# A change to a kernel

A Trainium2 kernel in Tile for eight cores. Each change is traced through the code before it is run; then its result is given, and at the end why.

## The inputs

From the reference program:

~~~python
kernel_name = 'mk_prb_d1_jaxref_r4_54702a'
~~~

The reference program's inputs, by name, type and shape, before any split over the cores:

~~~text
L0_attn_x: bfloat16 [2, 1024, 512]
L0_attn_wq: bfloat16 [512, 512]
L0_attn_bq: bfloat16 [512]
L0_attn_wk: bfloat16 [512, 512]
L0_attn_bk: bfloat16 [512]
L0_attn_wv: bfloat16 [512, 512]
L0_attn_bv: bfloat16 [512]
L0_attn_wo: bfloat16 [512, 512]
L0_attn_bo: bfloat16 [512]
L0_ffn_W_router: bfloat16 [512, 8]
L0_ffn_W_gate: bfloat16 [512, 1376]
L0_ffn_W_up: bfloat16 [512, 1376]
L0_ffn_W_down: bfloat16 [1376, 512]
L0_ffn_sA_gate: bfloat16 [512, 8]
L0_ffn_sB_gate: bfloat16 [8, 1376]
L0_ffn_sA_up: bfloat16 [512, 8]
L0_ffn_sB_up: bfloat16 [8, 1376]
L0_ffn_sA_down: bfloat16 [1376, 8]
L0_ffn_sB_down: bfloat16 [8, 512]
L0_ffn_A_gate: bfloat16 [8, 512, 8]
L0_ffn_B_gate: bfloat16 [8, 8, 1376]
L0_ffn_A_up: bfloat16 [8, 512, 8]
L0_ffn_B_up: bfloat16 [8, 8, 1376]
L0_ffn_A_down: bfloat16 [8, 1376, 8]
L0_ffn_B_down: bfloat16 [8, 8, 512]
L0_ffn_expert_bias: bfloat16 [8]
~~~

## The kernel

This version passes the check below.

~~~python
import concourse.bass as bass
import concourse.tile as tile
from concourse import mybir
from concourse.masks import make_identity
from concourse.libnrt import (
    PhysicalAddress,
    get_dma_mask_from_physical,
    logical_to_physical_core_id,
)
BF = mybir.dt.bfloat16
F32 = mybir.dt.float32
ALU = mybir.AluOpType
ACTF = mybir.ActivationFunctionType
AX = mybir.AxisListType
D = 512
H = 16
DFF = 1376
FM = 1280
FT = DFF - FM
BLK = [(0, 256, 2), (256, 512, 4), (768, 608, 4)]
TILES = [(b, slice(j, 128 * n, n), 128) for b, (_, _, n) in enumerate(BLK) for j in range(n)] + [(2, slice(512, 608), FT)]
NT = len(TILES)
OFF = [0, 2, 6]
PAIRS = [(0, 1), (2, 3), (4, 5), (6, 7), (8, 9), (10,)]
T = 2
E8 = 8
def input_shard_spec():
    sq = (("core_a", "core_b"), "hbm")
    return {
        "L0_attn_x": ("core_a", ("core_b", "hbm"), None),
        "L0_attn_wq": sq,
        "L0_attn_wk": sq,
        "L0_attn_wv": sq,
        "L0_attn_wo": sq,
    }
def kernel(tc, ins, outs):
    nc = tc.nc
    a = lambda n: ins["L0_attn_" + n]
    f = lambda n: ins["L0_ffn_" + n]
    out = outs[0]
    groups = [list(range(8))]
    with (
        tc.tile_pool(name="w", bufs=1) as wp,
        tc.tile_pool(name="s", bufs=1) as sp,
        tc.tile_pool(name="tmp", bufs=2) as tp,
        tc.tile_pool(name="ps", bufs=1, space=bass.MemoryType.PSUM) as pp,
    ):
        def bank(shape, dtype, tag, bufs):
            return pp.tile(shape, dtype, tag=tag, name=tag, bufs=bufs)
        def cols(k):
            return slice(256 * (k // 2) + k % 2, 256 * (k // 2) + 256, 2)
        with tc.manual_schedule():
            body(nc, tc, wp, sp, tp, bank, cols, a, f, out, groups)
def body(nc, tc, wp, sp, tp, bank, cols, a, f, out, groups):
    ones = sp.tile([128, 256], BF, name="ones")
    nc.vector.memset(ones[:], 1.0)
    ident = sp.tile([128, 128], BF, name="ident")
    make_identity(nc, ident[:])
    eps = sp.tile([128, 1], F32, name="eps")
    nc.vector.memset(eps[:], 1e-5)
    expo = sp.tile([128, 1], F32, name="expo")
    sd = sp.tile([128, T], F32, name="sd")
    mask = sp.tile([128, 128], BF, name="mask")
    nc.vector.memset(mask[:], 0.0)
    for q in range(4):
        nc.vector.memset(mask[32 * q : 32 * q + 32, 32 * q : 32 * q + 32], 1.0)
    wsel = sp.tile([128, T, 9], F32, name="wsel")
    nc.vector.memset(wsel[:, :, 0:1], 0.125)
    lans = sp.tile([128, T, 4, 32], BF, name="lans")
    nc.vector.memset(lans[:], 0.0)
    pid = nc.vector.partition_id()
    va_sb = sp.tile([128, T, 4, 130], BF, name="va_sb")
    nc.vector.memset(va_sb[:, :, :, 128:130], 1.0)
    x_sb = sp.tile([128, T, D], BF, name="x_sb")
    x_v = a("x")[:, :, :].rearrange("b (p t) d -> p (b t) d", t=T)
    nc.sync.dma_start(out=x_sb[:, 0, :], in_=x_v[:, 0, :])
    nc.scalar.dma_start(out=x_sb[:, 1, :], in_=x_v[:, 1, :])
    nc.scalar.activation(expo[:], eps[:], ACTF.Sqrt)
    ws_sb = wp.tile([128, 4, 256], BF, name="ws_sb")
    def load_ws(i):
        nc.sync.dma_start(out=ws_sb[:, i, :], in_=a(("wk", "wv", "wq", "wo")[i])[:, :])
    def load_row(name):
        t = wp.tile([1, D], BF, name=name + "_row")
        nc.gpsimd.dma_start(out=t[:], in_=a(name)[:].rearrange("(o c) -> o c", o=1))
        return t
    A_raw = wp.tile([128, 18, 4, 8], BF, name="A_raw")
    def load_a(i, nm):
        for h in range(2):
            nc.sync.dma_start(
                out=A_raw[:, 8 * i : 8 * i + 8, 2 * h : 2 * h + 2, :].rearrange("p e k r -> p e (k r)"),
                in_=f("A_" + nm)[:, 256 * h : 256 * h + 256, :].rearrange("e (p k) r -> p e (k r)", k=2),
            )
        nc.sync.dma_start(
            out=A_raw[:, 16 + i, :, :].rearrange("p (h k) r -> p h (k r)", h=2),
            in_=f("sA_" + nm)[:, :].rearrange("(h p k) r -> p h (k r)", h=2, k=2),
        )
    W_sb = {}
    for nm in ("gate", "up"):
        W_sb[nm] = [wp.tile([128, 4, c], BF, name=f"W_{nm}{b}") for b, (_, c, _) in enumerate(BLK)]
    def load_w(b, nm, eng):
        base, c, _ = BLK[b]
        for h in range(2):
            eng.dma_start(
                out=W_sb[nm][b][:, 2 * h : 2 * h + 2, :],
                in_=f("W_" + nm)[256 * h : 256 * h + 256, base : base + c].rearrange("(p k) f -> p k f", k=2),
            )
    Bx = wp.tile([128, DFF], BF, name="Bx")
    Bs = wp.tile([128, DFF], BF, name="Bs")
    load_ws(0)
    load_ws(1)
    load_w(0, "up", nc.gpsimd)
    load_w(0, "gate", nc.sync)
    load_ws(2)
    eb_sb = wp.tile([128, E8], BF, name="eb_sb")
    wall = [wp.tile([128, 8, 256], BF, name=f"wall{i}") for i in range(4)]
    first = tc.collective(replica_groups=groups, shared_outs=[w[:] for w in wall[0:3]], sems=3)
    cc = first.__enter__()
    wr_sb = wp.tile([128, 4, E8], BF, name="wr_sb")
    nc.gpsimd.dma_start(
        out=wr_sb[:].rearrange("p (h k) e -> p h (k e)", h=2),
        in_=f("W_router")[:, :].rearrange("(h p k) e -> p h (k e)", h=2, k=2),
    )
    bk_row = load_row("bk")
    cc.wait_entry_barrier(synchronizes=[w[:] for w in wall[0:3]])
    load_ws(3)
    nc.sync.dma_start(out=eb_sb[:], in_=f("expert_bias")[:].rearrange("(o c) -> o c", o=1).to_broadcast([128, E8]))
    warm = bank([128, 256], F32, "g", 2)
    for i in range(10):
        nc.tensor.matmul(warm[:], lhsT=ones[:, 0:128], rhs=ones[:], start=True, stop=True)
    st = sp.tile([128, T, 6], F32, name="st")
    mv = sp.tile([128, T, 2], F32, name="mv")
    rstd = sp.tile([128, T], F32, name="rstd")
    nrstd = sp.tile([128, T], F32, name="nrstd")
    nmean = sp.tile([128, T], F32, name="nmean")
    xn = sp.tile([128, T, D], BF, name="xn")
    xT = sp.tile([128, 4, T, 128], BF, name="xT")
    xnT = sp.tile([128, 4, T, 128], BF, name="xnT")
    def transpose_x(src, t, tag):
        ps = bank([128, 4, 128], BF, tag, 2)
        for k in range(4):
            nc.tensor.transpose(ps[:, k, :], src[:, t, cols(k)], ident[:])
        return ps
    wsT = [wp.tile([128, 2, 128], BF, name=f"wsT{i}") for i in range(4)]
    def transpose_ws(i):
        ps = bank([128, 2, 128], BF, "tr", 2)
        for kk in range(2):
            nc.tensor.transpose(ps[:, kk, :], ws_sb[:, i, kk::2], ident[:])
        return ps
    def share(cc, i, sem):
        return cc.remote_dma_broadcast_einops(
            wall[i][:], wsT[i][:].rearrange("p k c -> p (k c)"), remote_sem=sem, repeat="R p c -> S p R c"
        )
    wv4 = [w[:].rearrange("p (j h) (k c) -> p j h k c", h=2, k=2) for w in wall]
    def sq_rhs(i, k):
        return wv4[i][:, :, k // 2, k % 2, :]
    def sq_lhsT(i, k, j):
        return wv4[i][:, j, k // 2, k % 2, :]
    for t in range(T):
        nc.vector.bn_stats(st[:, t, :], x_sb[:, t, :])
        nc.vector.bn_aggr(mv[:, t, :], st[:, t, :])
    def xn_of(t):
        nc.vector.reciprocal(rstd[:, t : t + 1], sd[:, t : t + 1])
        nc.vector.tensor_scalar(
            xn[:, t, :], x_sb[:, t, :], mv[:, t, 0:1], rstd[:, t : t + 1], ALU.subtract, ALU.mult
        )
    nc.scalar.activation(sd[:, 0:1], mv[:, 0, 1:2], ACTF.Sqrt, bias=eps[:])
    def gu_bank(nm):
        return bank([128, 2, 256], F32, "g" if nm == "gate" else "u", 2)
    def gu_mm(nm, i, ps, s_, first):
        for jx, j in enumerate(PAIRS[i]):
            b, cs_, rows = TILES[j]
            for k in range(4):
                nc.tensor.matmul(
                    ps[0:rows, jx, s_],
                    lhsT=W_sb[nm][b][:, k, cs_],
                    rhs=xnT[:, k, :, :].rearrange("p t c -> p (t c)")[:, s_],
                    start=(first and jx == 0 and k == 0),
                    stop=False,
                )
    def gu_main(nm, i):
        ps = gu_bank(nm)
        gu_mm(nm, i, ps, slice(0, 256), True)
        return ps
    H0, H1 = slice(0, 128), slice(128, 256)
    xps = [transpose_x(x_sb, 0, "misc")]
    wps = transpose_ws(0)
    nc.scalar.copy(wsT[0][:], wps[:])
    nc.scalar.activation(sd[:, 1:2], mv[:, 1, 1:2], ACTF.Sqrt, bias=eps[:])
    xn_of(0)
    xn_of(1)
    xps.append(transpose_x(x_sb, 1, "misc"))
    wps = transpose_ws(1)
    nc.scalar.copy(wsT[1][:], wps[:])
    ps = transpose_x(xn, 0, "u")
    nc.scalar.copy(xnT[:, :, 0, :], ps[:])
    wps = transpose_ws(2)
    nc.scalar.copy(wsT[2][:], wps[:])
    G, U = {}, {}
    U[0] = gu_bank("up")
    gu_mm("up", 0, U[0], H0, True)
    ps = transpose_x(xn, 1, "tr")
    nc.vector.tensor_copy(xnT[:, :, 1, :], ps[:])
    nc.scalar.copy(xT[:, :, 0, :], xps[0][:])
    nc.vector.tensor_copy(xT[:, :, 1, :], xps[1][:])
    nc.scalar.activation(expo[:], eps[:], ACTF.Exp)
    G[0] = gu_bank("gate")
    gu_mm("gate", 0, G[0], H0, True)
    gu_mm("up", 0, U[0], H1, False)
    rl = bank([128, 3, E8], F32, "misc", 2)
    for k in range(4):
        nc.tensor.matmul(rl[:, 2, :], lhsT=ones[:, 0:128], rhs=wr_sb[:, k, :], start=(k == 0), stop=(k == 3))
    for t in range(T):
        for k in range(4):
            nc.tensor.matmul(rl[:, t, :], lhsT=xT[:, k, t, :], rhs=wr_sb[:, k, :], start=(k == 0), stop=(k == 3))
    gu_mm("gate", 0, G[0], H1, False)
    incs = [share(cc, i, cc.sems[i]) for i in range(2)]
    bq_sb = wp.tile([128, 4], BF, name="bq_sb")
    with nc.allow_non_contiguous_dma(reason="bias column"):
        nc.gpsimd.dma_start(out=bq_sb[:], in_=a("bq")[:].rearrange("(j p) -> p j", p=128))
    incs.append(share(cc, 2, cc.sems[2]))
    nc.gpsimd.memset(A_raw[0:1, 0, 0, 0:1], 0.0)
    load_a(0, "gate")
    load_a(1, "up")
    for i in range(3):
        cc.wait_inc(cc.sems[i], incs[i], acquire=[wall[i][:]])
    first.__exit__(None, None, None)
    load_w(1, "gate", nc.sync)
    load_w(1, "up", nc.sync)
    for i, nm in enumerate(("gate", "up")):
        nc.sync.dma_start(out=Bx[64 * i : 64 * i + 64, :], in_=f("B_" + nm)[:, :, :].rearrange("e r f -> (e r) f"))
        for q in range(2):
            r0 = 64 * i + 32 * q
            nc.sync.dma_start(out=Bs[r0 : r0 + 8, :], in_=f("sB_" + nm)[:, :])
    load_w(2, "gate", nc.sync)
    load_w(2, "up", nc.sync)
    bv_c = wp.tile([128, 4, 32], BF, name="bv_c")
    for q in range(4):
        src = a("bv")[:].rearrange("(o j q e) -> o q j e", o=1, q=4, e=32)[:, q, :, :]
        nc.sync.dma_start(out=bv_c[32 * q : 32 * q + 32, :, :], in_=src.to_broadcast([32, 4, 32]))
    nc.vector.tensor_scalar(nmean[:], mv[:, :, 0], -1.0, None, ALU.mult)
    nc.vector.tensor_scalar(nrstd[:], rstd[:], -1.0, None, ALU.mult)
    cs = sp.tile([128, E8], F32, name="cs")
    nc.vector.tensor_copy(cs[:], rl[:, 2, :])
    lg = sp.tile([128, T, E8], F32, name="lg")
    ex = sp.tile([128, T, E8], F32, name="ex")
    for t in range(T):
        nc.vector.scalar_tensor_tensor(lg[:, t, :], cs[:], nmean[:, t : t + 1], rl[:, t, :], ALU.mult, ALU.add)
    for t in range(T):
        nc.vector.tensor_scalar(lg[:, t, :], lg[:, t, :], nrstd[:, t : t + 1], 80.0, ALU.mult, ALU.min)
    nc.scalar.activation(ex[:], lg[:], ACTF.Exp)
    sc = sp.tile([128, T, E8], F32, name="sc")
    nc.vector.tensor_scalar(ex[:], ex[:], 1.0, None, ALU.add)
    nc.vector.reciprocal(sc[:], ex[:])
    bi = sp.tile([128, T, E8], F32, name="bi")
    nc.vector.tensor_tensor(bi[:], sc[:], eb_sb[:].unsqueeze(1).to_broadcast([128, T, E8]), ALU.add)
    m8 = sp.tile([128, T, 8], F32, name="m8")
    rp = sp.tile([128, T, 8], F32, name="rp")
    for t in range(T):
        nc.vector.max(m8[:, t, :], bi[:, t, :])
    nc.vector.memset(m8[:, :, 2:8], -3.0e38)
    for t in range(T):
        nc.vector.match_replace(rp[:, t, :], m8[:, t, :], bi[:, t, :], 3.0e38)
    sel = sp.tile([128, T, E8], F32, name="sel")
    nc.vector.tensor_tensor(sel[:], rp[:], bi[:], ALU.not_equal)
    nc.vector.tensor_tensor(sel[:], sel[:], sc[:], ALU.mult)
    sm = sp.tile([128, T], F32, name="sm")
    nc.vector.tensor_reduce(sm[:], sel[:], AX.X, ALU.add)
    nc.vector.tensor_scalar(sm[:], sm[:], 1e-8, 8.0, ALU.add, ALU.mult)
    rs = sp.tile([128, T], F32, name="rs")
    nc.vector.reciprocal(rs[:], sm[:])
    nc.vector.tensor_tensor(
        wsel[:, :, 1:9], sel[:], rs[:].unsqueeze(2).to_broadcast([128, T, E8]), ALU.mult
    )
    wps = transpose_ws(3)
    nc.scalar.copy(wsT[3][:], wps[:])
    kk_sb = sp.tile([128, T, D], BF, name="kk_sb")
    kps = []
    for t in range(T):
        kp = bank([128, D], F32, "g" if t == 0 else "tr", 2)
        nc.tensor.matmul(kp[:], lhsT=ones[0:1, 0:128], rhs=bk_row[:], start=True, stop=False)
        kps.append(kp)
    for t in range(T):
        kp = kps[t]
        for k in range(4):
            nc.tensor.matmul(kp[:], lhsT=xnT[:, k, t, :], rhs=sq_rhs(0, k), start=False, stop=(k == 3))
        r = tp.tile([128, D], F32, name="kr")
        e = tp.tile([128, D], F32, name="ke")
        nc.scalar.activation(r[:], kp[:], ACTF.Relu, scale=-1.0)
        nc.scalar.activation(e[:], r[:], ACTF.Exp, scale=-1.0)
        nc.vector.scalar_tensor_tensor(kk_sb[:, t, :], kp[:], 1.0, e[:], ALU.add, ALU.max)
    for t in range(T):
        vp = bank([128, 4, 128], F32, "u" if t == 0 else "misc", 2)
        for k in range(4):
            nc.tensor.matmul(vp[:], lhsT=xnT[:, k, t, :], rhs=sq_rhs(1, k), start=(k == 0), stop=(k == 3))
        nc.scalar.copy(va_sb[:, t, :, 0:128], vp[:])
    bqn = sp.tile([128, 4], F32, name="bqn")
    bqp = sp.tile([128, 4], F32, name="bqp")
    nc.vector.tensor_scalar(bqn[:], bq_sb[:], -1.0, None, ALU.mult)
    nc.vector.tensor_scalar(bqp[:], bq_sb[:], 1.0, None, ALU.add)
    qT = sp.tile([128, 4, T * 128], BF, name="qT")
    def q_mm(jj):
        qp = bank([128, 2, 256], F32, "tr", 2)
        for j in range(2):
            jb = jj * 2 + j
            for k in range(4):
                nc.tensor.matmul(
                    qp[:, j, :], lhsT=sq_lhsT(2, k, jb), rhs=xnT[:, k, :, :], start=(k == 0), stop=(k == 3)
                )
        return qp
    def q_elu(jj, qp):
        r = tp.tile([128, 2, 256], F32, name="kr")
        e = tp.tile([128, 2, 256], F32, name="ke")
        for j in range(2):
            nc.scalar.activation(r[:, j, :], qp[:, j, :], ACTF.Relu, scale=-1.0, bias=bqn[:, 2 * jj + j : 2 * jj + j + 1])
        nc.scalar.activation(e[:], r[:], ACTF.Exp, scale=-1.0)
        for j in range(2):
            jb = jj * 2 + j
            nc.vector.scalar_tensor_tensor(
                qT[:, jb, :], qp[:, j, :], bqp[:, jb : jb + 1], e[:, j, :], ALU.add, ALU.max
            )
    kv_my = sp.tile([128, 4, 33], BF, name="kv_my")
    kv_all = sp.tile([128, 8, 4 * 33], BF, name="kv_all")
    DB = BLK + [(FM, FT, 1)]
    wd_sb = [wp.tile([min(128, c), n, D], BF, name=f"wd{b}") for b, (_, c, n) in enumerate(DB)]
    q0 = q_mm(0)
    lap = bank([128, T, 144], F32, "misc", 2)
    for t in range(T):
        for k in range(4):
            nc.tensor.matmul(
                lap[:, t, :], lhsT=xnT[:, k, t, :], rhs=A_raw[:, :, k, :], start=(t == 0 and k == 0), stop=(t == 1 and k == 3)
            )
    lan = sp.tile([128, T, 128], BF, name="lan")
    for t in range(T):
        nc.vector.tensor_tensor(
            lan[:, t, :].rearrange("p (g e r) -> p g e r", g=2, e=8),
            lap[:, t, 0:128].rearrange("p (g e r) -> p g e r", g=2, e=8),
            wsel[:, t, 1:9].unsqueeze(1).unsqueeze(3).to_broadcast([128, 2, 8, 8]),
            ALU.mult,
        )
        nc.scalar.activation(
            lans[:, t, :, 0:8].rearrange("p (g a) r -> p g a r", g=2),
            lap[:, t, 128:144].rearrange("p (g r) -> p g r", g=2).unsqueeze(2).to_broadcast([128, 2, 2, 8]),
            ACTF.Copy,
            scale=0.125,
        )
    for jj in range(2):
        kvp = bank([128, 2, 130], F32, "misc", 2)
        for j in range(2):
            jb = jj * 2 + j
            for t in range(T):
                nc.tensor.matmul(
                    kvp[:, j, :],
                    lhsT=kk_sb[:, t, jb * 128 : jb * 128 + 128],
                    rhs=va_sb[:, t, jb, :],
                    start=(t == 0),
                    stop=(t == T - 1),
                )
        copy = nc.vector.tensor_copy if jj == 0 else nc.scalar.copy
        for q in range(4):
            s = slice(32 * q, 32 * q + 32)
            copy(kv_my[s, 2 * jj : 2 * jj + 2, 0:32], kvp[s, :, 32 * q : 32 * q + 32])
        copy(kv_my[:, 2 * jj : 2 * jj + 2, 32:33], kvp[:, :, 128:129])
    q_elu(0, q0)
    G[1] = gu_main("gate", 1)
    lat = bank([128, 2, T, 128], BF, "tr", 2)
    for t in range(T):
        nc.tensor.transpose(lat[:, 0, t, :], lan[:, t, :], ident[:])
        nc.tensor.transpose(lat[:, 1, t, :], lans[:, t, :, :].rearrange("p g r -> p (g r)"), ident[:])
    la = sp.tile([128, 2, 256], BF, name="la")
    nc.vector.tensor_copy(la[:].rearrange("p i c -> p (i c)"), lat[:].rearrange("p i t c -> p (i t c)"))
    U[1] = gu_main("up", 1)
    hT = [sp.tile([128, 2, 256], BF, name=f"hT{i}") for i in range(len(PAIRS))]
    def bcols(t, j):
        b, cs_, _ = TILES[j]
        return t[:, slice(BLK[b][0] + cs_.start, BLK[b][0] + cs_.stop, cs_.step)]
    def lora(ia, ib):
        for i in (ia, ib):
            for jx, j in enumerate(PAIRS[i]):
                rows = TILES[j][2]
                for ps, r0 in ((G[i], 0), (U[i], 64)):
                    nc.tensor.matmul(
                        ps[0:rows, jx, :],
                        lhsT=bcols(Bx, j)[r0 : r0 + 64, :],
                        rhs=la[r0 : r0 + 64, 0, :],
                        start=False,
                        stop=False,
                    )
        for jx in range(2):
            for q, i in enumerate((ia, ib)):
                if jx < len(PAIRS[i]):
                    j = PAIRS[i][jx]
                    rows = TILES[j][2]
                    for ps, r0 in ((G[i], 32 * q), (U[i], 64 + 32 * q)):
                        nc.tensor.matmul(
                            ps[0:rows, jx, :],
                            lhsT=bcols(Bs, j)[r0 : r0 + 8, :],
                            rhs=la[r0 : r0 + 8, 1, :],
                            start=False,
                            stop=(jx == len(PAIRS[i]) - 1),
                        )
    def act(ia, ib):
        S = {}
        for i in (ia, ib):
            n, rows = len(PAIRS[i]), TILES[PAIRS[i][0]][2]
            th = tp.tile([128, 2, 256], F32, name="th")
            S[i] = (n, rows, th)
            nc.scalar.activation(th[0:rows, 0:n, :], G[i][0:rows, 0:n, :], ACTF.Tanh, scale=0.5)
            nc.vector.scalar_tensor_tensor(
                th[0:rows, 0:n, :], th[0:rows, 0:n, :], 1.0, G[i][0:rows, 0:n, :], ALU.add, ALU.mult
            )
        for i in (ia, ib):
            n, rows, th = S[i]
            nc.vector.scalar_tensor_tensor(
                hT[i][0:rows, 0:n, :], th[0:rows, 0:n, :], 0.5, U[i][0:rows, 0:n, :], ALU.mult, ALU.mult
            )
    lora(0, 1)
    q1 = q_mm(1)
    act(0, 1)
    q_elu(1, q1)
    with tc.collective(replica_groups=groups, shared_outs=[wall[3][:], kv_all[:]], sems=2) as cc:
        inckv = cc.remote_dma_broadcast_einops(
            kv_all[:], kv_my[:].rearrange("p j e -> p (j e)"), remote_sem=cc.sems[0], repeat="R p c -> S p R c"
        )
        cc.wait_inc(cc.sems[0], inckv, acquire=[kv_all[:]])
        inco = share(cc, 3, cc.sems[1])
        for b in (1, 2, 3):
            nc.gpsimd.memset(wd_sb[b][0:1, 0, 0:1], 0.0)
        cc.wait_inc(cc.sems[1], inco, acquire=[wall[3][:]])
    for b, (base, c, n) in enumerate(DB):
        p = min(128, c)
        rows = slice(base, base + p * n)
        nc.sync.dma_start(out=wd_sb[b][:], in_=f("W_down")[rows, :].rearrange("(p j) d -> p j d", j=n))
    Ad_sb = []
    Bd_sb = wp.tile([72, D], BF, name="Bd_sb")
    with nc.allow_non_contiguous_dma(reason="narrow factors"):
        for b, (base, c, n) in enumerate(DB):
            p = min(128, c)
            rows = slice(base, base + p * n)
            t = wp.tile([p, 9, n, 8], BF, name=f"Ad{b}")
            nc.sync.dma_start(out=t[:, 0, :, :], in_=f("sA_down")[rows, :].rearrange("(p j) r -> p j r", j=n))
            nc.sync.dma_start(out=t[:, 1:9, :, :], in_=f("A_down")[:, rows, :].rearrange("e (p j) r -> p e j r", j=n))
            Ad_sb.append(t)
    nc.sync.dma_start(out=Bd_sb[0:8, :], in_=f("sB_down")[:, :])
    nc.sync.dma_start(out=Bd_sb[8:72, :], in_=f("B_down")[:, :, :].rearrange("e r d -> (e r) d"))
    bo_b = wp.tile([128, D], BF, name="bo_b")
    nc.sync.dma_start(out=bo_b[:], in_=a("bo")[:].rearrange("(o c) -> o c", o=1).to_broadcast([128, D]))
    kvs = sp.tile([128, 4, 33], F32, name="kvs")
    base = (pid // 4) * 4
    nc.vector.tensor_reduce(
        kvs[:], kv_all[:, bass.ds(base, 4), :].rearrange("p r (j e) -> p j e r", j=4), AX.X, ALU.add
    )
    kvk = sp.tile([128, 4, 132], BF, name="kvk")
    kvf = sp.tile([128, 4, 32], F32, name="kvf")
    nc.vector.tensor_tensor(kvf[:], bv_c[:], kvs[:, :, 32:33].to_broadcast([128, 4, 32]), ALU.mult)
    nc.vector.tensor_tensor(kvf[:], kvf[:], kvs[:, :, 0:32], ALU.add)
    nc.vector.tensor_tensor(
        kvk[:, :, 0:128].rearrange("p j (q e) -> p j q e", q=4),
        kvf[:].unsqueeze(2).to_broadcast([128, 4, 4, 32]),
        mask[:].rearrange("p (q e) -> p q e", q=4).unsqueeze(1).to_broadcast([128, 4, 4, 32]),
        ALU.mult,
    )
    nc.vector.tensor_tensor(
        kvk[:, :, 128:132],
        mask[:, 0:128:32].unsqueeze(1).to_broadcast([128, 4, 4]),
        kvs[:, :, 32:33].to_broadcast([128, 4, 4]),
        ALU.mult,
    )
    xb = sp.tile([128, T, D], F32, name="xb")
    for t in range(T):
        nc.gpsimd.tensor_tensor(xb[:, t, :], x_sb[:, t, :], bo_b[:], ALU.add)
    G[2] = gu_main("gate", 2)
    G[3] = gu_main("gate", 3)
    U[2] = gu_main("up", 2)
    U[3] = gu_main("up", 3)
    lora(2, 3)
    act(2, 3)
    oT = sp.tile([128, 4, 256], BF, name="oT")
    o_sbs = [sp.tile([128, 4, 4, 32], BF, name=f"o_sb{t}") for t in range(T)]
    def nd_mm(t, jj, tag):
        nd = bank([128, 2, 132], F32, tag, 2)
        for j in range(2):
            nc.tensor.matmul(
                nd[:, j, :], lhsT=qT[:, 2 * jj + j, 128 * t : 128 * t + 128], rhs=kvk[:, 2 * jj + j, :], start=True, stop=True
            )
        rd = tp.tile([128, 2, 4], F32, name="rd")
        nc.vector.tensor_scalar(rd[:], nd[:, :, 128:132], 1e-8, None, ALU.add)
        nc.vector.reciprocal(rd[:], rd[:])
        nc.vector.tensor_tensor(
            o_sbs[t][:, 2 * jj : 2 * jj + 2, :, :],
            nd[:, :, 0:128].rearrange("p j (q e) -> p j q e", q=4),
            rd[:].unsqueeze(3).to_broadcast([128, 2, 4, 32]),
            ALU.mult,
        )
    nd_mm(0, 0, "misc")
    nd_mm(0, 1, "misc")
    nd_mm(1, 0, "tr")
    CH = [(0, 0, 512), (1, 0, 256), (1, 256, 256)]
    GR = [(1, 4), (4, 8)]
    mine = [sp.tile([128, n], BF, name=f"mine{c}") for c, (_, _, n) in enumerate(CH)]
    every = [sp.tile([128, 8, n], BF, name=f"every{c}") for c, (_, _, n) in enumerate(CH)]
    h2n = sp.tile([128, T, 72], BF, name="h2n")
    h2 = sp.tile([72, 256], BF, name="h2")
    def h_of(j, t):
        return hT[j // 2][0 : TILES[j][2], j % 2, 128 * t : 128 * t + 128]
    def out_attn(c, op):
        t, c0, n = CH[c]
        for k in range(4):
            r = sq_rhs(3, k)[:, c0 // 128 : (c0 + n) // 128, :]
            nc.tensor.matmul(op[:], lhsT=oT[:, k, 128 * t : 128 * t + 128], rhs=r, start=False, stop=False)
    def out_ffn(c, op, j0, j1):
        t, c0, n = CH[c]
        for j in range(j0, j1):
            b, _, rows = TILES[j]
            w = wd_sb[3][:, 0, c0 : c0 + n] if rows == FT else wd_sb[b][:, j - OFF[b], c0 : c0 + n]
            nc.tensor.matmul(op[:], lhsT=h_of(j, t), rhs=w, start=(j == 0), stop=False)
    def lora_down(t):
        h2p = bank([128, 72], F32, "misc", 2)
        for j, (b, _, rows) in enumerate(TILES):
            w = Ad_sb[3][:, :, 0, :] if rows == FT else Ad_sb[b][:, :, j - OFF[b], :]
            nc.tensor.matmul(h2p[:], lhsT=h_of(j, t), rhs=w, start=(j == 0), stop=(j == NT - 1))
        nc.vector.tensor_tensor(
            h2n[:, t, :].rearrange("p (e r) -> p e r", e=9),
            h2p[:].rearrange("p (e r) -> p e r", e=9),
            wsel[:, t, :].unsqueeze(2).to_broadcast([128, 9, 8]),
            ALU.mult,
        )
    def turn_h2(t):
        ps = bank([72, 128], BF, "misc", 2)
        nc.tensor.transpose(ps[:], h2n[:, t, :], ident[:])
        nc.scalar.copy(h2[:, 128 * t : 128 * t + 128], ps[:])
    def finish(c, op):
        t, c0, n = CH[c]
        nc.tensor.matmul(op[:], lhsT=h2[:, 128 * t : 128 * t + 128], rhs=Bd_sb[:, c0 : c0 + n], start=False, stop=True)
        nc.vector.tensor_tensor(mine[c][:], op[:], xb[:, t, c0 : c0 + n], ALU.add)
    def out_bank(c):
        return bank([128, CH[c][2]], F32, "tr", 2)
    def turn_o(t):
        ps = bank([128, 4, 128], BF, "misc", 2)
        o_f = o_sbs[t][:].rearrange("p j q e -> p (j q e)")
        for k in range(4):
            nc.tensor.transpose(ps[:, k, :], o_f[:, cols(k)], ident[:])
        nc.scalar.copy(oT[:, :, 128 * t : 128 * t + 128], ps[:])
    op = out_bank(0)
    out_ffn(0, op, 0, 2)
    nd_mm(1, 1, "misc")
    G[4] = gu_main("gate", 4)
    G[5] = gu_main("gate", 5)
    U[4] = gu_main("up", 4)
    U[5] = gu_main("up", 5)
    lora(4, 5)
    act(4, 5)
    turn_o(0)
    turn_o(1)
    out_ffn(0, op, 2, 8)
    out_attn(0, op)
    lora_down(0)
    lora_down(1)
    out_ffn(0, op, 8, NT)
    turn_h2(0)
    turn_h2(1)
    op1 = out_bank(1)
    out_ffn(1, op1, 0, 4)
    finish(0, op)
    out_ffn(1, op1, 4, NT)
    out_attn(1, op1)
    finish(1, op1)
    op2 = out_bank(2)
    out_ffn(2, op2, 0, NT)
    out_attn(2, op2)
    finish(2, op2)
    out_v = out[:, :, :].flatten_outer_dims().rearrange("(r p t) d -> t p r d", r=8, t=T)
    with tc.collective(replica_groups=groups, shared_outs=[e[:] for e in every], sems=len(CH) * len(GR)) as cc:
        for arm in tc.SwitchCoreId([mybir.EngineType.Pool, mybir.EngineType.SP], n=128):
            rank = arm.logical % 8
            root = arm.logical - rank
            if rank == 0:
                cc.wait_entry_barrier(synchronizes=[e[:] for e in every])
                for c, (t, c0, n) in enumerate(CH):
                    nc.sync.dma_start(out=out_v[t][:, 0, c0 : c0 + n], in_=mine[c][:])
                    for g, (r0, r1) in enumerate(GR):
                        inc = 0
                        for r in range(r0, r1):
                            src = logical_to_physical_core_id(root + r, arm.node_id_4)
                            inc += get_dma_mask_from_physical(src, int(arm) % 128).bit_count()
                        cc.wait_inc(cc.sems[2 * c + g], inc, acquire=[every[c][:, r0:r1, :]])
                        nc.sync.dma_start(out=out_v[t][:, r0:r1, c0 : c0 + n], in_=every[c][:, r0:r1, :])
            else:
                dst = logical_to_physical_core_id(root, arm.node_id_4)
                pa = PhysicalAddress.from_phys(dst)
                m = get_dma_mask_from_physical(int(arm) % 128, dst)
                for c in range(len(CH)):
                    cc.remote_dma(
                        every[c][:, rank, :],
                        mine[c][:],
                        remote_sem=cc.sems[2 * c + (rank >= GR[1][0])],
                        pid=pa.pnc,
                        routing_id=pa.rid,
                        dma_engine_mask=m,
                    )
~~~

## The check

Each version is built for the chip and then run in the instruction-level simulator with its race detector on. The run must end, and the outputs must be finite and agree with the reference within bounds. A version can fail by a data race, a semaphore race, a deadlock, NaN or inf, wrong values, a read of memory that it has not written, or a refusal by the build. The simulator fills memory that was never written with NaN and refuses most reads of bytes that still belong to an earlier tile. Tile gives a tile its slot at its first write; tiles of one tag take their slots in the order in which the code first writes them, while other ready work may be reordered; a deadlock over slots is found when the kernel is built.

## Change 1, to the kernel above

~~~diff
--- before.py
+++ after.py
@@ -74,11 +74,11 @@
     x_sb = sp.tile([128, T, D], BF, name="x_sb")
     x_v = a("x")[:, :, :].rearrange("b (p t) d -> p (b t) d", t=T)
     nc.sync.dma_start(out=x_sb[:, 0, :], in_=x_v[:, 0, :])
-    nc.scalar.dma_start(out=x_sb[:, 1, :], in_=x_v[:, 1, :])
+    ws_sb = wp.tile([128, 4, 256], BF, name="ws_sb")
+    def load_ws(i, eng=nc.sync):
+        eng.dma_start(out=ws_sb[:, i, :], in_=a(("wk", "wv", "wq", "wo")[i])[:, :])
+    load_ws(0, nc.scalar)
     nc.scalar.activation(expo[:], eps[:], ACTF.Sqrt)
-    ws_sb = wp.tile([128, 4, 256], BF, name="ws_sb")
-    def load_ws(i):
-        nc.sync.dma_start(out=ws_sb[:, i, :], in_=a(("wk", "wv", "wq", "wo")[i])[:, :])
     def load_row(name):
         t = wp.tile([1, D], BF, name=name + "_row")
         nc.gpsimd.dma_start(out=t[:], in_=a(name)[:].rearrange("(o c) -> o c", o=1))
@@ -106,7 +106,7 @@
             )
     Bx = wp.tile([128, DFF], BF, name="Bx")
     Bs = wp.tile([128, DFF], BF, name="Bs")
-    load_ws(0)
+    nc.sync.dma_start(out=x_sb[:, 1, :], in_=x_v[:, 1, :])
     load_ws(1)
     load_w(0, "up", nc.gpsimd)
     load_w(0, "gate", nc.sync)
@@ -155,17 +155,13 @@
         return wv4[i][:, :, k // 2, k % 2, :]
     def sq_lhsT(i, k, j):
         return wv4[i][:, j, k // 2, k % 2, :]
-    for t in range(T):
-        nc.vector.bn_stats(st[:, t, :], x_sb[:, t, :])
-        nc.vector.bn_aggr(mv[:, t, :], st[:, t, :])
     def xn_of(t):
         nc.vector.reciprocal(rstd[:, t : t + 1], sd[:, t : t + 1])
         nc.vector.tensor_scalar(
             xn[:, t, :], x_sb[:, t, :], mv[:, t, 0:1], rstd[:, t : t + 1], ALU.subtract, ALU.mult
         )
-    nc.scalar.activation(sd[:, 0:1], mv[:, 0, 1:2], ACTF.Sqrt, bias=eps[:])
-    def gu_bank(nm):
-        return bank([128, 2, 256], F32, "g" if nm == "gate" else "u", 2)
+    def gu_bank(nm, tag=None):
+        return bank([128, 2, 256], F32, tag or ("g" if nm == "gate" else "u"), 2)
     def gu_mm(nm, i, ps, s_, first):
         for jx, j in enumerate(PAIRS[i]):
             b, cs_, rows = TILES[j]
@@ -177,29 +173,34 @@
                     start=(first and jx == 0 and k == 0),
                     stop=False,
                 )
-    def gu_main(nm, i):
-        ps = gu_bank(nm)
+    def gu_main(nm, i, tag=None):
+        ps = gu_bank(nm, tag)
         gu_mm(nm, i, ps, slice(0, 256), True)
         return ps
     H0, H1 = slice(0, 128), slice(128, 256)
-    xps = [transpose_x(x_sb, 0, "misc")]
     wps = transpose_ws(0)
     nc.scalar.copy(wsT[0][:], wps[:])
-    nc.scalar.activation(sd[:, 1:2], mv[:, 1, 1:2], ACTF.Sqrt, bias=eps[:])
+    nc.vector.bn_stats(st[:, 0, :], x_sb[:, 0, :])
+    nc.vector.bn_aggr(mv[:, 0, :], st[:, 0, :])
+    nc.scalar.activation(sd[:, 0:1], mv[:, 0, 1:2], ACTF.Sqrt, bias=eps[:])
+    nc.vector.bn_stats(st[:, 1, :], x_sb[:, 1, :])
     xn_of(0)
-    xn_of(1)
-    xps.append(transpose_x(x_sb, 1, "misc"))
+    nc.vector.bn_aggr(mv[:, 1, :], st[:, 1, :])
+    xps = [transpose_x(x_sb, 0, "misc")]
     wps = transpose_ws(1)
     nc.scalar.copy(wsT[1][:], wps[:])
+    xps.append(transpose_x(x_sb, 1, "misc"))
+    nc.scalar.activation(sd[:, 1:2], mv[:, 1, 1:2], ACTF.Sqrt, bias=eps[:])
+    xn_of(1)
     ps = transpose_x(xn, 0, "u")
     nc.scalar.copy(xnT[:, :, 0, :], ps[:])
     wps = transpose_ws(2)
     nc.scalar.copy(wsT[2][:], wps[:])
+    ps = transpose_x(xn, 1, "tr")
+    nc.vector.tensor_copy(xnT[:, :, 1, :], ps[:])
     G, U = {}, {}
     U[0] = gu_bank("up")
     gu_mm("up", 0, U[0], H0, True)
-    ps = transpose_x(xn, 1, "tr")
-    nc.vector.tensor_copy(xnT[:, :, 1, :], ps[:])
     nc.scalar.copy(xT[:, :, 0, :], xps[0][:])
     nc.vector.tensor_copy(xT[:, :, 1, :], xps[1][:])
     nc.scalar.activation(expo[:], eps[:], ACTF.Exp)
@@ -323,26 +324,6 @@
     DB = BLK + [(FM, FT, 1)]
     wd_sb = [wp.tile([min(128, c), n, D], BF, name=f"wd{b}") for b, (_, c, n) in enumerate(DB)]
     q0 = q_mm(0)
-    lap = bank([128, T, 144], F32, "misc", 2)
-    for t in range(T):
-        for k in range(4):
-            nc.tensor.matmul(
-                lap[:, t, :], lhsT=xnT[:, k, t, :], rhs=A_raw[:, :, k, :], start=(t == 0 and k == 0), stop=(t == 1 and k == 3)
-            )
-    lan = sp.tile([128, T, 128], BF, name="lan")
-    for t in range(T):
-        nc.vector.tensor_tensor(
-            lan[:, t, :].rearrange("p (g e r) -> p g e r", g=2, e=8),
-            lap[:, t, 0:128].rearrange("p (g e r) -> p g e r", g=2, e=8),
-            wsel[:, t, 1:9].unsqueeze(1).unsqueeze(3).to_broadcast([128, 2, 8, 8]),
-            ALU.mult,
-        )
-        nc.scalar.activation(
-            lans[:, t, :, 0:8].rearrange("p (g a) r -> p g a r", g=2),
-            lap[:, t, 128:144].rearrange("p (g r) -> p g r", g=2).unsqueeze(2).to_broadcast([128, 2, 2, 8]),
-            ACTF.Copy,
-            scale=0.125,
-        )
     for jj in range(2):
         kvp = bank([128, 2, 130], F32, "misc", 2)
         for j in range(2):
@@ -360,14 +341,37 @@
             s = slice(32 * q, 32 * q + 32)
             copy(kv_my[s, 2 * jj : 2 * jj + 2, 0:32], kvp[s, :, 32 * q : 32 * q + 32])
         copy(kv_my[:, 2 * jj : 2 * jj + 2, 32:33], kvp[:, :, 128:129])
-    q_elu(0, q0)
+    lap = bank([128, T, 144], F32, "tr", 2)
+    for t in range(T):
+        for k in range(4):
+            nc.tensor.matmul(
+                lap[:, t, :], lhsT=xnT[:, k, t, :], rhs=A_raw[:, :, k, :], start=(t == 0 and k == 0), stop=(t == 1 and k == 3)
+            )
+    lan = sp.tile([128, T, 128], BF, name="lan")
+    for t in range(T):
+        nc.vector.tensor_tensor(
+            lan[:, t, :].rearrange("p (g e r) -> p g e r", g=2, e=8),
+            lap[:, t, 0:128].rearrange("p (g e r) -> p g e r", g=2, e=8),
+            wsel[:, t, 1:9].unsqueeze(1).unsqueeze(3).to_broadcast([128, 2, 8, 8]),
+            ALU.mult,
+        )
+        nc.vector.tensor_scalar(
+            lans[:, t, :, 0:8].rearrange("p (g a) r -> p g a r", g=2),
+            lap[:, t, 128:144].rearrange("p (g r) -> p g r", g=2).unsqueeze(2).to_broadcast([128, 2, 2, 8]),
+            0.125,
+            None,
+            ALU.mult,
+        )
+    q1 = q_mm(1)
     G[1] = gu_main("gate", 1)
-    lat = bank([128, 2, T, 128], BF, "tr", 2)
+    lat = bank([128, 2, T, 128], BF, "misc", 2)
     for t in range(T):
         nc.tensor.transpose(lat[:, 0, t, :], lan[:, t, :], ident[:])
         nc.tensor.transpose(lat[:, 1, t, :], lans[:, t, :, :].rearrange("p g r -> p (g r)"), ident[:])
     la = sp.tile([128, 2, 256], BF, name="la")
     nc.vector.tensor_copy(la[:].rearrange("p i c -> p (i c)"), lat[:].rearrange("p i t c -> p (i t c)"))
+    q_elu(0, q0)
+    q_elu(1, q1)
     U[1] = gu_main("up", 1)
     hT = [sp.tile([128, 2, 256], BF, name=f"hT{i}") for i in range(len(PAIRS))]
     def bcols(t, j):
@@ -399,24 +403,13 @@
                             stop=(jx == len(PAIRS[i]) - 1),
                         )
     def act(ia, ib):
-        S = {}
         for i in (ia, ib):
             n, rows = len(PAIRS[i]), TILES[PAIRS[i][0]][2]
-            th = tp.tile([128, 2, 256], F32, name="th")
-            S[i] = (n, rows, th)
-            nc.scalar.activation(th[0:rows, 0:n, :], G[i][0:rows, 0:n, :], ACTF.Tanh, scale=0.5)
-            nc.vector.scalar_tensor_tensor(
-                th[0:rows, 0:n, :], th[0:rows, 0:n, :], 1.0, G[i][0:rows, 0:n, :], ALU.add, ALU.mult
-            )
-        for i in (ia, ib):
-            n, rows, th = S[i]
-            nc.vector.scalar_tensor_tensor(
-                hT[i][0:rows, 0:n, :], th[0:rows, 0:n, :], 0.5, U[i][0:rows, 0:n, :], ALU.mult, ALU.mult
-            )
+            sg = tp.tile([128, 2, 256], F32, name="sg")
+            nc.scalar.activation(sg[0:rows, 0:n, :], G[i][0:rows, 0:n, :], ACTF.Silu)
+            nc.vector.tensor_tensor(hT[i][0:rows, 0:n, :], sg[0:rows, 0:n, :], U[i][0:rows, 0:n, :], ALU.mult)
     lora(0, 1)
-    q1 = q_mm(1)
     act(0, 1)
-    q_elu(1, q1)
     with tc.collective(replica_groups=groups, shared_outs=[wall[3][:], kv_all[:]], sems=2) as cc:
         inckv = cc.remote_dma_broadcast_einops(
             kv_all[:], kv_my[:].rearrange("p j e -> p (j e)"), remote_sem=cc.sems[0], repeat="R p c -> S p R c"
@@ -468,32 +461,31 @@
     xb = sp.tile([128, T, D], F32, name="xb")
     for t in range(T):
         nc.gpsimd.tensor_tensor(xb[:, t, :], x_sb[:, t, :], bo_b[:], ALU.add)
-    G[2] = gu_main("gate", 2)
+    G[2] = gu_main("gate", 2, "misc")
+    U[2] = gu_main("up", 2, "misc")
     G[3] = gu_main("gate", 3)
-    U[2] = gu_main("up", 2)
     U[3] = gu_main("up", 3)
+    oT = sp.tile([128, 4, 256], BF, name="oT")
+    o_sb = sp.tile([128, T, 4, 4, 32], BF, name="o_sb")
+    den = bank([128, T, 4, 4], F32, "g", 2)
+    num = [bank([128, 4, 128], F32, "tr", 2) for t in range(T)]
+    for t in range(T):
+        for j in range(4):
+            q_ = qT[:, j, 128 * t : 128 * t + 128]
+            nc.tensor.matmul(den[:, t, j, :], lhsT=q_, rhs=kvk[:, j, 128:132], start=True, stop=True)
+            nc.tensor.matmul(num[t][:, j, :], lhsT=q_, rhs=kvk[:, j, 0:128], start=True, stop=True)
+    rd = sp.tile([128, T, 4, 4], F32, name="rd")
+    nc.vector.tensor_scalar(rd[:], den[:], 1e-8, None, ALU.add)
+    nc.vector.reciprocal(rd[:], rd[:])
+    for t in range(T):
+        nc.vector.tensor_tensor(
+            o_sb[:, t, :, :, :],
+            num[t][:].rearrange("p j (q e) -> p j q e", q=4),
+            rd[:, t, :, :].unsqueeze(3).to_broadcast([128, 4, 4, 32]),
+            ALU.mult,
+        )
     lora(2, 3)
     act(2, 3)
-    oT = sp.tile([128, 4, 256], BF, name="oT")
-    o_sbs = [sp.tile([128, 4, 4, 32], BF, name=f"o_sb{t}") for t in range(T)]
-    def nd_mm(t, jj, tag):
-        nd = bank([128, 2, 132], F32, tag, 2)
-        for j in range(2):
-            nc.tensor.matmul(
-                nd[:, j, :], lhsT=qT[:, 2 * jj + j, 128 * t : 128 * t + 128], rhs=kvk[:, 2 * jj + j, :], start=True, stop=True
-            )
-        rd = tp.tile([128, 2, 4], F32, name="rd")
-        nc.vector.tensor_scalar(rd[:], nd[:, :, 128:132], 1e-8, None, ALU.add)
-        nc.vector.reciprocal(rd[:], rd[:])
-        nc.vector.tensor_tensor(
-            o_sbs[t][:, 2 * jj : 2 * jj + 2, :, :],
-            nd[:, :, 0:128].rearrange("p j (q e) -> p j q e", q=4),
-            rd[:].unsqueeze(3).to_broadcast([128, 2, 4, 32]),
-            ALU.mult,
-        )
-    nd_mm(0, 0, "misc")
-    nd_mm(0, 1, "misc")
-    nd_mm(1, 0, "tr")
     CH = [(0, 0, 512), (1, 0, 256), (1, 256, 256)]
     GR = [(1, 4), (4, 8)]
     mine = [sp.tile([128, n], BF, name=f"mine{c}") for c, (_, _, n) in enumerate(CH)]
@@ -536,13 +528,12 @@
         return bank([128, CH[c][2]], F32, "tr", 2)
     def turn_o(t):
         ps = bank([128, 4, 128], BF, "misc", 2)
-        o_f = o_sbs[t][:].rearrange("p j q e -> p (j q e)")
+        o_f = o_sb[:, t, :, :, :].rearrange("p j q e -> p (j q e)")
         for k in range(4):
             nc.tensor.transpose(ps[:, k, :], o_f[:, cols(k)], ident[:])
         nc.scalar.copy(oT[:, :, 128 * t : 128 * t + 128], ps[:])
     op = out_bank(0)
     out_ffn(0, op, 0, 2)
-    nd_mm(1, 1, "misc")
     G[4] = gu_main("gate", 4)
     G[5] = gu_main("gate", 5)
     U[4] = gu_main("up", 4)
~~~

### Trace

1. The hunks in order.
(a) `ws_sb` and `load_ws` move up; slice 0 goes on the scalar queue.
(b) `x_sb[:, 1, :]` goes on sync, in place of `load_ws(0)`.
(c) The statistics loop is removed; `gu_bank` gains a `tag`.
(d) `gu_main` gains a `tag`; transposes, statistics and square roots are reordered; the second `xn` transpose moves ahead of `U[0]`.
(e) `lap` leaves its place before `kvp`.
(f) `lap` returns after `kvp` under tag "tr"; `lans` is written by VectorE; `q1` moves up; `lat` takes tag "misc"; both `q_elu` calls follow `la`.
(g) `act` uses Silu and a tile `sg`; the old `q1` and `q_elu(1, q1)` go.
(h) `G[2]`, `U[2]` take "misc"; `den` ("g") and `num` ("tr") replace `nd_mm`; `o_sb`, `rd` are single tiles.
(i) `turn_o` reads `o_sb`; the late `nd_mm(1, 1, "misc")` goes.

2. Hunks (a) and (b): does each byte of `ws_sb` and `x_sb` still have a writer before its reader? `load_ws(0, nc.scalar)` writes slice 0, `load_ws(1)`, `(2)`, `(3)` use the default `eng=nc.sync`. `x_sb` column 0 is loaded first, column 1 by the new sync line. `transpose_ws(0)` and both `bn_stats` come later. ScalarE and SP both issue HWDGE copies, and no cast occurs. Both halves have a writer under the name that is read.

3. Hunks (c) and (d): the statistics order. `st`, `mv` are allocated before the new lines. For t=0: `bn_stats`, `bn_aggr`, the Sqrt into `sd[:, 0:1]`, then `xn_of(0)`. For t=1: `bn_stats` is before `xn_of(0)`, `bn_aggr` after it, then Sqrt into `sd[:, 1:2]`, then `xn_of(1)`. Could the in-order queues lock? ScalarE runs copy `wsT[0]`, Sqrt 0, copy `wsT[1]`, Sqrt 1. VectorE waits for Sqrt 0 at `xn_of(0)`, and Sqrt 0 needs only `bn_aggr` 0. Copy `wsT[1]` needs TensorE's `transpose_ws(1)`, behind `xps` 0 only, which needs `x_sb` alone. No edge points backward.

4. Tag "tr", two slots, by first write: `wps0` s0, `wps1` s1, `wps2` s0 after the copy to `wsT[0]`, `xn` 1 on s1 after the copy to `wsT[1]`, `wps3` s0, `kp` 1 on s1, `q0` s0 after the copy to `wsT[3]`. Next comes `lap` on s1, freed by the `kk_sb` write of t=1. Then `q1`: `q0` is still live, since `q_elu(0, q0)` is printed later. Is a slot available? The readers of `lap` are the `lan` and `lans` instructions, all printed before `q1 = q_mm(1)`. So `q1` takes s1 with no dependence on `q_elu`. Then `num[0]`, `num[1]` take the slots of `q0`, `q1`, released by the two `q_elu` calls. `op` and `op1` take those of the `num` tiles, released by the `o_sb` products, and `op2` takes that of `op` after `finish(0, op)`, which is printed earlier.

5. Tag "misc": `xps` 0 and 1, `rl` after `xT` copy 0, `vp` 1 after `xT` copy 1, `kvp` 0 after the reads of `rl`, `kvp` 1 after the copy of `vp` 1, `lat` after the copies of `kvp` 0, `G[2]` after those of `kvp` 1, `U[2]` after the `la` copy. The next first write is `turn_o(0)`, with `G[2]` and `U[2]` both live until `act(2, 3)`. Does anything take "misc" in between? Three of the four old `nd_mm` calls did and all are gone; `out_bank` uses "tr". `act(2, 3)` precedes `turn_o`, so two slots suffice.

6. Tags "g" and "u". "g": `warm`, `G[0]`, `kp` 0, `G[1]`, `G[3]`, `den`, `G[4]`, `G[5]`. `G[3]` and `den` take the slots of `G[0]` and `G[1]`, freed by `act(0, 1)`. `G[4]` and `G[5]` follow the read of `den` and `act(2, 3)`. "u": `xn` 0, `U[0]`, `vp` 0, `U[1]`, `U[3]`, `U[4]`, `U[5]`; `U[3]` and `U[4]` reuse `U[0]`, `U[1]`, and `U[5]` waits for `act(2, 3)`. Every release is printed before the write that needs it.

7. Cross-engine order around hunk (f). TensorE: `q0`, `kvp` 0, `kvp` 1, `lap`, `q1`, `G[1]`, `lat`, `U[1]`, `lora`. VectorE: copies of `kvp` 0, `lan` and `lans`, `la`, the `qT` writes. ScalarE: copies of `kvp` 1, then Relu and Exp. `q1` waits for VectorE's `lan` and `lans` instructions, which read `lap`; the `lan` ones also read `wsel`. `la` waits for `lat`. Nothing here waits on a later instruction of its own chain.

8. Legality and value of the new `lans` write. Input is PSUM fp32 of shape [128, 2, 2, 8] with a broadcast step; output is bf16 SBUF of the same shape; the immediate is 0.125 under `ALU.mult`. VectorE reads PSUM, with one tensor input. The value equals the old Copy with scale 0.125. Columns 8 to 31 remain zero from the opening memset.

9. Written bits in `den` and `num`. `den` is 2*4*4 fp32 = 128 bytes, `num[t]` is 512 fp32 = 2048 bytes, exactly one bank. Each matmul there has `start=True, stop=True`. Does a later start spoil an earlier column? The Trainium skill's PSUM page says a first-matmul flag clears the bits of the whole bank on the written quadrants and leaves the data. None of these 16 products is accumulated further, so t=0, j=0 survives through t=1, j=3. For `lap`, the only start is t=0, k=0, so the t=1, k=0 matmul finds clear bits and overwrites.

10. Shapes and values of the attention end. `rd[:, t, j, q]` is 1/(den + 1e-8) with `den` from `kvk[:, j, 128:132]`; `num[t][:, j, (q e)]` uses columns 0 to 127 of the same `kvk`. The product reads one PSUM and one SBUF tensor. `o_sb[:, t]` flattens to (j q e), as before, with 512 columns for `cols(k)`. `qT` blocks 0 to 3 are written by both `q_elu` calls, ahead of `num`. All 16 (j, q) groups of each token are covered.

11. Does moving `den` before `lora(2, 3)` create a cycle with the collective? `kvk` depends on `kv_all`, acquired inside the preceding block, whose source `kv_my` is complete before `lora(0, 1)`. `lora(2, 3)` is not needed by it. The semaphores and the wait amounts in the collectives are unchanged.

12. Hunk (g): the old value is 0.5*(tanh(G/2)+1)*G*U = G*sigmoid(G)*U, which is Silu(G)*U. The ScalarE page names Silu as an activation function. `sg[0:rows, 0:n, :]` is written over exactly what is read; for pair 5, rows = 96 and n = 1. The product has `U` as its sole PSUM input. The `sg` tile has the size of the old `th` and two slots; `rd` and `o_sb` leave SBUF practically level. The builder's choice of table set is not printed; only its cost is in question here.

13. Weighing: no slot wait points at a later release, every new operand is legal, and the algebra is preserved. The riskiest new access is `q1` taking a "tr" slot while `q0` is live; the `lan` and `lans` reads of `lap`, printed before `q1 = q_mm(1)`, close it. The residue is the simulator's Silu. The forecast is a pass.

Verdict before the run: it passes the check (chance of passing: 87 in 100).

### Result

The version passed the check.

## Why change 1 passed

A near version read memory that it had not written, or went out of bounds:

~~~text
concourse.bass_interp.WorkerFailure: Worker process crashed during simulation: 1 (exit code 1), 2 (exit code 1), 3 (exit code 1), 4 (exit code 1), 5 (exit code 1), 6 (exit code 1), 7 (exit code 1), 8 (exit code 1)
Worker 1 raised RuntimeError: Attempt to read data for sbuf tensor sd_118 (id: 10) accessed memory that's uninitialized
(The other workers' errors are in this exception's `raised`, and on stderr.)
~~~

From that version to this one:

~~~diff
--- before.py
+++ after.py
@@ -161,10 +161,4 @@
             xn[:, t, :], x_sb[:, t, :], mv[:, t, 0:1], rstd[:, t : t + 1], ALU.subtract, ALU.mult
         )
-    nc.vector.bn_stats(st[:, 0, :], x_sb[:, 0, :])
-    nc.vector.bn_aggr(mv[:, 0, :], st[:, 0, :])
-    nc.vector.bn_stats(st[:, 1, :], x_sb[:, 1, :])
-    xn_of(0)
-    nc.vector.bn_aggr(mv[:, 1, :], st[:, 1, :])
-    xn_of(1)
     def gu_bank(nm, tag=None):
         return bank([128, 2, 256], F32, tag or ("g" if nm == "gate" else "u"), 2)
@@ -187,5 +181,10 @@
     wps = transpose_ws(0)
     nc.scalar.copy(wsT[0][:], wps[:])
+    nc.vector.bn_stats(st[:, 0, :], x_sb[:, 0, :])
+    nc.vector.bn_aggr(mv[:, 0, :], st[:, 0, :])
     nc.scalar.activation(sd[:, 0:1], mv[:, 0, 1:2], ACTF.Sqrt, bias=eps[:])
+    nc.vector.bn_stats(st[:, 1, :], x_sb[:, 1, :])
+    xn_of(0)
+    nc.vector.bn_aggr(mv[:, 1, :], st[:, 1, :])
     xps = [transpose_x(x_sb, 0, "misc")]
     wps = transpose_ws(1)
@@ -193,4 +192,5 @@
     xps.append(transpose_x(x_sb, 1, "misc"))
     nc.scalar.activation(sd[:, 1:2], mv[:, 1, 1:2], ACTF.Sqrt, bias=eps[:])
+    xn_of(1)
     ps = transpose_x(xn, 0, "u")
     nc.scalar.copy(xnT[:, :, 0, :], ps[:])
~~~

The easiest place to break is the reordered statistics chain. `xn_of(t)` starts with `nc.vector.reciprocal(rstd[:, t : t + 1], sd[:, t : t + 1])`, and only the ScalarE Sqrt instructions write `sd`. In the passing version `nc.scalar.activation(sd[:, 0:1], ...)` is printed before `xn_of(0)`, and `nc.scalar.activation(sd[:, 1:2], ...)` before `xn_of(1)`. Each read therefore has an earlier writer that Tile can order it after.

The near version issued both `xn_of` calls among the statistics lines, ahead of both Sqrt lines. `sd` is a fresh `sp.tile`, so its bytes had no writer yet. All eight workers crashed, and worker 1 named `sd_118` as uninitialized. The column is not named; likely it was `sd[:, 0:1]`, read by the first reciprocal.

The deciding rule is the check's own: a version can fail by a read of memory that it has not written, as the near version did at the reciprocal's read of `sd`. Tile's tracking follows the order in which accesses are traced, so it cannot make a read wait for a writer printed later. On a chip the reciprocal would take whatever bytes SBUF held, giving a wrong `rstd` (not run). The rest of the change holds through its slot order: the readers of `lap` stand before `q1 = q_mm(1)`, and `act(2, 3)` before `turn_o(0)`.

The trace in hindsight. The forecast was right. Step 3 decided it: it lists the Sqrt into `sd[:, 0:1]` before `xn_of(0)` and the one into `sd[:, 1:2]` before `xn_of(1)`, though it asks only whether the queues lock. Step 13 ranks `q1` beside a live `q0` as riskiest, while the near run failed at `sd`.

Step 3 has two false phrases. One is that Sqrt 0 "needs only `bn_aggr` 0": it also reads `eps` and stands behind the copy to `wsT[0]` in ScalarE's queue. The other is that `transpose_ws(1)` is "behind `xps` 0 only, which needs `x_sb` alone". On TensorE the ten `warm` matmuls and `transpose_ws(0)` are also printed before it, and `xps` 0 also reads `ident`. The conclusion survives.

The pass settles step 13's doubt about the simulator's Silu, within the check's bounds. No step rested on left-out lines.

To carry over. When a change splits a chain across engines and moves its pieces, check for each consumer that the instruction writing its operand, here the Sqrt filling `sd` before `xn_of`, is still printed before it.
